# A change to a kernel

A Trainium2 kernel in raw Bass. Each change is traced through the code before it is run; then its result is given, and at the end why.

## The inputs

From the reference program:

~~~python
kernel_name = 'mk_xattn_ffn_d1_seqx_r2_d0a17a'
~~~

The reference program's inputs, by name, type and shape:

~~~text
x: float32 [4, 1024, 1024]
ctx_2048: float32 [4, 1024, 1024]
mask_Bx1xS2_ff0: float32 [4, 1, 1024]
L0_ffn_router_w: float32 [32, 1024]
L0_ffn_e_bias: float32 [32]
L0_ffn_W_gate: float32 [32, 1024, 512]
L0_ffn_W_up: float32 [32, 1024, 512]
L0_ffn_W_down: float32 [32, 512, 1024]
L0_ffn_shared_gate: float32 [1024, 1024]
L0_ffn_shared_up: float32 [1024, 1024]
L0_ffn_shared_down: float32 [1024, 1024]
~~~

## The kernel

This version passes the check below. Parts that the changes do not touch are left out, as marked.

~~~python
from contextlib import ExitStack
import numpy as np
import concourse.bass as bass
from concourse import mybir
ALU = mybir.AluOpType
ACT = mybir.ActivationFunctionType
AX = mybir.AxisListType
F32 = mybir.dt.float32
F16 = mybir.dt.float16
BF16 = mybir.dt.bfloat16
I32 = mybir.dt.int32
U32 = mybir.dt.uint32
P = 128
# ... lines 14 to 18 left out
X_SCALE = 2.0 ** 10
W_SCALE = 2.0 ** 4
H_SCALE = 2.0 ** -2
UP_PROJ = 1.0 / (X_SCALE * W_SCALE)
DOWN_PROJ = 1.0 / (H_SCALE * W_SCALE)
NO_SLOT = 1.0e6
ROUTED_SCALE = 2.5
def moe_kernel(nc, x, ctx_in, mask, router_t, e_bias, w_gate, w_up, w_down, sh_gate, sh_up, sh_down, out,
# ... lines 27 to 42 left out
    HALF = 512
# ... lines 44 to 47 left out
    with ExitStack() as stack:
        def sb(name, shape, dt):
            return stack.enter_context(nc.sbuf_tensor(name, shape, dt))
        def sem(name):
            return stack.enter_context(nc.semaphore(name))
        W = sb("W", [P, 49152], F16)
        BIG = sb("BIG", [P, 24576], BF16)
# ... lines 55 to 102 left out
        picks = sb("picks", [P, NT, E], BF16)
        cum = sb("cum", [P, E], F32)
        cumb = sb("cumb", [P, E], BF16)
        dest = sb("dest", [P, NT * TOPK], U32)
        payload = sb("payload", [P, NT * TOPK, 2], F32)
        tab = sb("tab", [HC, COLS, 2], F32)
        gidx = sb("gidx", [HC, COLS], U32)
        sidx = sb("sidx", [HC, COLS], U32)
        wts = sb("wts", [HC, COLS], F32)
        gix = sb("gix", [HC, 4], U32)
        six = sb("six", [HC, 4], U32)
        PS = [stack.enter_context(nc.psum_tensor(f"ps{i}", [P, 512], F32)) for i in range(8)]
        def wview(at, k, n):
            return W[:, at:at + k * n].rearrange("p (k n) -> p k n", k=k)
        SW = [[wview((2 * m + v) * 8192, 8, 1024) for v in range(2)] for m in range(3)]
        EW = [[[wview(b * 24576 + (2 * m + v) * 4096, KI if m == 2 else KD, D if m == 2 else I) for v in range(2)]
               for m in range(3)] for b in range(2)]
        p1_slot = [W[:, s * 8192:(s + 1) * 8192].bitcast(F32) for s in range(4)]
        sw_stage = [W[:, 32768 + 4096 * s:32768 + 4096 * (s + 1)].bitcast(F32) for s in range(4)]
        sd_stage = [BIG[:, 8192 + 4096 * s:8192 + 4096 * (s + 1)].bitcast(F32) for s in range(2)]
        ctx0 = [BIG[:, 8192 + 4096 * m:8192 + 4096 * (m + 1)].bitcast(F32) for m in range(4)]
        ctx_ring = [BIG[:, 16384 + 2048 * s:16384 + 2048 * (s + 1)].bitcast(F32) for s in range(2)]
        mask_sb = BIG[:, 20480:22528].bitcast(F32)
        M_main = BIG[:, 22528:24576].bitcast(F32)
        M_first = XT[:, 0:2048].bitcast(F32)
        ew_stage = [BIG[:, 4096 * m:4096 * (m + 1)].bitcast(F32) for m in range(6)]
        xbuf = [X[:, b * NT * D:(b + 1) * NT * D].rearrange("p (t d) -> p t d", t=NT) for b in range(2)]
        xn = [FR[:, j * D:(j + 1) * D] for j in range(NT)]
        xqT = FR[:, 2048:3072].bitcast(BF16).rearrange("p (k t) -> p k t", k=KD)
        xq = [FR[:, 3072 + 512 * j:3072 + 512 * (j + 1)].bitcast(BF16) for j in range(NT)]
        xT = [XT[:, v * KD * G:(v + 1) * KD * G].rearrange("p (k t) -> p k t", k=KD) for v in range(2)]
        hT = [HH[:, v * KS * G:(v + 1) * KS * G].rearrange("p (k t) -> p k t", k=KS) for v in range(2)]
        eT = [XT[:, v * KD * G:v * KD * G + KD * C].rearrange("p (k t) -> p k t", k=KD) for v in range(2)]
        ehT = [HH[:, v * KS * G:v * KS * G + KI * C].rearrange("p (k t) -> p k t", k=KI) for v in range(2)]
        sig = [SG[:, b * G:(b + 1) * G] for b in range(2)]
        h32 = [SG[:, (2 + b) * G:(3 + b) * G] for b in range(2)]
        gup = SG[:, 4 * G:5 * G]
        rw_f = SG[:, 0:KD * E].rearrange("p (k e) -> p k e", k=KD)
        zeros = HH[0:HC, :].bitcast(F32)
        slot_init = FR[0:E, 0:2 * C].rearrange("p (s w) -> p s w", s=C)
        ybuf = [X[0:HC, b * 2048:(b + 1) * 2048].rearrange("p (t d) -> p t d", t=2) for b in range(2)]
        xg = [FR[0:HC, b * 2048:(b + 1) * 2048].rearrange("p (t d) -> p t d", t=2) for b in range(2)]
        logit_ps = PS[2][0:2 * E, 0:G]
        score_ps = PS[3][:, 0:NT * E]
        pos_ps = PS[3][:, 64:64 + NT * E].rearrange("p (t e) -> p t e", t=NT)
        ld_small = sem("ld_small")
        ld_p1 = [sem(f"ld_p1_{s}") for s in range(4)]
        ld_c0 = [sem(f"ld_c0_{m}") for m in range(4)]
        ld_sw = [sem(f"ld_sw{s}") for s in range(6)]
        ld_x = [sem(f"ld_x{b}") for b in range(2)]
        ld_mask = sem("ld_mask")
        ld_ctx = [sem(f"ld_ctx{b}") for b in range(2)]
        ld_tab = sem("ld_tab")
        ld_ew = [sem(f"ld_ew{m}") for m in range(6)]
        ld_xg = [sem(f"ld_xg{b}") for b in range(2)]
        st_init = sem("st_init")
        st_xn = [sem(f"st_xn{j}") for j in range(NT)]
        st_out = [sem(f"st_out{b}") for b in range(2)]
        st_slot = sem("st_slot")
        st_y = [sem(f"st_y{b}") for b in range(2)]
        consts_ready = sem("consts_ready")
        pool_step = sem("pool_step")
        ve1_ready, rs1_ready, nb1_ready, ln1_done, p1_done = map(sem, ("ve1_ready", "rs1_ready", "nb1_ready", "ln1_done", "p1_done"))
        amax_ready, amax_all, scales_ready = map(sem, ("amax_ready", "amax_all", "scales_ready"))
        sw_hi, sw_lo, rw_hi, rw_lo = map(sem, ("sw_hi", "sw_lo", "rw_hi", "rw_lo"))
        pe_gu, pe_xq, pe_xa, pe_xt, pe_dn, pe_lg, pe_lt, pe_pos = map(
            sem, ("pe_gu", "pe_xq", "pe_xa", "pe_xt", "pe_dn", "pe_lg", "pe_lt", "pe_pos"))
        a_v, a_cv, a_xq, a_xn, a_xh, a_sig, a_hh, a_lg, a_sc = map(
            sem, ("a_v", "a_cv", "a_xq", "a_xn", "a_xh", "a_sig", "a_hh", "a_lg", "a_sc"))
        d_q, d_cq, d_x2, d_var, d_nb, d_xl, d_t, d_h, d_hl, d_out, d_picks, d_route, d_chain = map(
            sem, ("d_q", "d_cq", "d_x2", "d_var", "d_nb", "d_xl", "d_t", "d_h", "d_hl", "d_out", "d_picks",
                  "d_route", "d_chain"))
        p_xm, p_rs, p_carry = map(sem, ("p_xm", "p_rs", "p_carry"))
        x_gu, x_xt, x_dn, x_hi, x_lo, x_sig, x_hh, x_xh, x_y, x_t, x_h, x_hl, x_xl = map(
            sem, ("x_gu", "x_xt", "x_dn", "x_hi", "x_lo", "x_sig", "x_hh", "x_xh", "x_y", "x_t", "x_h", "x_hl", "x_xl"))
        def wait(eng, s, value):
            if isinstance(value, int) and value <= 0:
                return
            eng.wait_ge(s, value)
        def settle(eng):
            eng.wait_ge(consts_ready, 2)
        def carry(engine, col):
            return engine.tensor_tensor(expo[:, col:col + 1], expo[:, 0:1], expo[:, 0:1], ALU.add)
        class Chain:
            def __init__(self, eng, s):
                self.eng, self.s, self.before, self.n = eng, s, 0, 0
            def do(self, ins):
                ins.then_inc(self.s, 1)
                self.n += 1
            def sync(self):
                self.eng.wait_ge(self.s, self.before + self.n)
            def link(self, ins):
                self.do(ins)
                self.sync()
            def close(self):
                self.before, self.n = self.before + self.n, 0
        SW_PIECES = [(m, kh, ih) for ih in range(2) for m in range(2) for kh in range(2)]
        SW_PIECES += [(2, kh, nh) for nh in range(2) for kh in range(2)]
        sw_dram = [sh_gate, sh_up, sh_down]
        def sw_slot(n):
            return (n % 4, sw_stage[n % 4]) if n < 8 else (4 + n % 2, sd_stage[n % 2])
        def sw_uses(n):
            return n // 4 + 1 if n < 8 else (n - 8) // 2 + 1
        def rows(dram, start, count):
            return dram[bass.ds(start, count), :]
        block = stack.enter_context(nc.Block())
        @block.sync
        def _(sp):
            sp.dma_start(rw_f, router_t.rearrange("(k p) e -> p k e", p=P)).then_inc(ld_small, 16)
            sp.dma_start(bias_sb[:, :], e_bias.partition_broadcast(P)).then_inc(ld_small, 16)
            def p1_load(c):
                wait(sp, p1_done, c - 3)
                src, r = (x, c * CH * P) if c < XCHUNKS else (ctx_in, (c - XCHUNKS + 2) * CH * P)
                sp.dma_start(p1_slot[c % 4].rearrange("p (t d) -> p t d", t=CH),
                             src[r:r + CH * P, :].rearrange("(t p) d -> p t d", p=P)).then_inc(ld_p1[c % 4], 16)
            def sw_load(n):
                s, stage = sw_slot(n)
                if n < 8:
                    wait(sp, sw_lo, n - 3)
                elif n < 10:
                    wait(sp, d_cq, 2 * (n - 8) + 2)
                else:
                    wait(sp, sw_lo, n - 1)
                m, kh, ih = SW_PIECES[n]
                sp.dma_start(stage.rearrange("p (k i) -> p k i", k=4),
                             sw_dram[m][kh * 512:(kh + 1) * 512, ih * 512:(ih + 1) * 512]
                             .rearrange("(k p) i -> p k i", p=P)).then_inc(ld_sw[s], 16)
            def x_load(f, b):
                sp.dma_start(xbuf[b], rows(x, f * G, G).rearrange("(t p) d -> p t d", p=P)).then_inc(ld_x[b], 16)
            def mask_load(f):
                sp.dma_start(mask_sb, rows(mask, f >> 2, 1).squeeze(0).partition_broadcast(P)).then_inc(ld_mask, 16)
            for c in range(XCHUNKS):
                p1_load(c)
                if c == 3:
                    sp.wait_ge(consts_ready, 2)
                    sp.dma_start(out[T:T + C, :].rearrange("(t p) d -> p t d", p=HC),
                                 zeros.rearrange("p (t d) -> p t d", t=2)).then_inc(st_init, 16)
                    sp.dma_start(slot_dram.rearrange("(e s) w -> e s w", e=E), slot_init).then_inc(st_init, 16)
            x_load(0, 0)
            for c in range(XCHUNKS, XCHUNKS + CCHUNKS):
                p1_load(c)
            for m in range(4):
                sp.dma_start(ctx0[m].rearrange("p (t d) -> p t d", t=2),
                             ctx_in[m * 256:(m + 1) * 256, :].rearrange("(t p) d -> p t d", p=P)).then_inc(ld_c0[m], 16)
            for n in range(4):
                sw_load(n)
            sp.wait_ge(d_cq, 8)
            mask_load(0)
            for n in range(4, 12):
                sw_load(n)
            def xn_stores(f):
                for j in range(NT):
                    wait(sp, a_xn, 2 * f + j + 1)
                    sp.dma_start(rows(xn_dram, f * G + j * P, P), xn[j]).then_inc(st_xn[j], 16)
            def group(g, r, front=True, ctx_piece=True):
                if front:
                    wait(sp, st_out[1 - r], (g + r) * 16)
                    x_load(g + 1, 1 - r)
                    wait(sp, p_xm, 2 * g + 2)
                    mask_load(g + 1)
                if ctx_piece:
                    for j in range(2):
                        wait(sp, d_cq, 2 * g + 8 - 1 + j)
                        sp.dma_start(ctx_ring[j], rows(ctx_in, (2 * g + 8 + j) * P, P)).then_inc(ld_ctx[j], 16)
                if front:
                    xn_stores(g + 1)
                for j in range(NT):
                    wait(sp, d_out, 4 * g + 2 * j + 2)
                    sp.dma_start(rows(out, g * G + j * P, P), xbuf[r][:, j, :]).then_inc(st_out[r], 16)
            xn_stores(0)
            group(0, 0)
            group(1, 1)
            with sp.Fori(1, 6) as pair:
                group(pair * 2, 0)
                group(pair * 2 + 1, 1)
            for g in range(12, GROUPS - 1):
                group(g, g % 2, ctx_piece=False)
            def ew_load(e, m):
                if m < 4:
                    src = rows((w_gate, w_up)[m // 2], e * D + (m % 2) * 512, 512)
                    dst = ew_stage[m].rearrange("p (k i) -> p k i", k=4)
                else:
                    src = rows(w_down, e * I + (m % 2) * 256, 256)
                    dst = ew_stage[m].rearrange("p (k i) -> p k i", k=2)
                sp.dma_start(dst, src.rearrange("(k p) i -> p k i", p=P)).then_inc(ld_ew[m], 16)
            sp.wait_ge(pe_xa, 4 * GROUPS)
            sp.wait_ge(p_xm, 2 * GROUPS)
            for m in range(6):
                ew_load(0, m)
            sp.wait_ge(st_slot, 16 * NT * TOPK * GROUPS)
            with nc.allow_non_contiguous_dma(reason="the slot table is read once"):
                sp.dma_start(tab[:, :, :], slot_dram.rearrange("(c p) w -> p c w", p=HC)).then_inc(ld_tab, 16)
            group(GROUPS - 1, 1, front=False, ctx_piece=False)
            with sp.Fori(1, E) as e:
                for m in range(6):
                    wait(sp, x_lo, e * 6 + (m - 5))
                    ew_load(e, m)
            sp.wait_ge(st_y[0], 16 * E)
            sp.wait_ge(st_y[1], 16 * E)
        @block.gpsimd
        def _(pool):
# ... lines 304 to 334 left out
            def pool_carry(before):
                wait(pool, p_carry, before)
# ... lines 337 to 342 left out
            def rstd2(f):
                wait(pool, a_xn, 2 * f)
# ... lines 345 to 377 left out
            def cols(e):
                return bass.ds(e * 2, 2)
            def gather(e, b, step, carries):
                gp.tensor_copy(gix[:, 2 * b:2 * b + 2], gidx[:, cols(e)]).then_inc(pool_step, 1)
# ... lines 382 to 388 left out
            def scatter(e, b, step, carries):
                gp.tensor_copy(six[:, 2 * b:2 * b + 2], sidx[:, cols(e)]).then_inc(pool_step, 1)
# ... lines 391 to 406 left out
            def expert(e, b, more=True):
# ... lines 408 to 410 left out
                else:
                    wait(pool, st_y[1], e * 16)
# ... lines 413 to 423 left out
            expert(1, 1)
            with pool.Fori(1, E // 2 - 1) as pair:
                expert(pair * 2, 0)
                expert(pair * 2 + 1, 1)
            expert(E - 2, 0, more=False)
            expert(E - 1, 1, more=False)
            for b in range(2):
                pool.wait_ge(st_y[b], 16 * E)
        @block.scalar
        def _(act):
            ac = nc.scalar
            def split_hi(n):
                s, stage = sw_slot(n)
                act.wait_ge(ld_sw[s], 16 * sw_uses(n))
                if n == 0:
                    act.wait_ge(p1_done, XCHUNKS + CCHUNKS)
                if n == 8:
                    act.wait_ge(sw_lo, 8)
                m, kh, ih = SW_PIECES[n]
                ac.activation(SW[m][0][:, kh * 4:kh * 4 + 4, ih * 512:(ih + 1) * 512],
                              stage.rearrange("p (k i) -> p k i", k=4), ACT.Copy, scale=W_SCALE).then_inc(sw_hi, 1)
            act.wait_ge(ld_small, 32)
            ac.activation(rw[:, :, 0:E], rw_f, ACT.Copy, scale=W_SCALE).then_inc(rw_hi, 1)
            for c in range(XCHUNKS):
                act.wait_ge(nb1_ready, c + 1)
                for t in range(CH):
                    at = p1_slot[c % 4][:, t * D:(t + 1) * D]
                    n = c * CH + t
                    ins = ac.activation(at, at, ACT.Identity, bias=b1[:, n:n + 1], scale=a1[:, n:n + 1])
                ins.then_inc(ln1_done, 1)
            def x_scaled(f, b):
                settle(act)
                act.wait_ge(ld_x[b], 16 * (f // 2 + 1) if isinstance(f, int) else (f - b) * 8 + 16)
                for j in range(NT):
                    settle(act)
                    wait(act, st_xn[j], 16 * f)
                    wait(act, pe_xt, 4 * f)
                    n = 2 * f + j
                    ac.activation(xn[j], xbuf[b][:, j, :], ACT.Identity, bias=b1[:, bass.ds(n, 1)],
                                  scale=a1[:, bass.ds(n, 1)]).then_inc(a_v, 1)
            def ctx_scaled(view):
                ac.activation(view, view, ACT.Copy, scale=sc1[:, 6:7]).then_inc(a_cv, 1)
            def xq_evac(f):
                wait(act, pe_xa, 4 * f)
                for j in range(NT):
                    act.wait_ge(pe_xq, 2 * f + j + 1)
                    ac.activation(xqT[:, :, j * P:(j + 1) * P],
                                  PS[6 + j][:, :].bitcast(BF16).rearrange("p (k t) -> p k t", k=KD),
                                  ACT.Copy).then_inc(a_xq, 1)
            def ln2(f, b):
                for j in range(NT):
                    act.wait_ge(d_nb, 2 * f + j + 1)
                    ac.activation(xn[j], xbuf[b][:, j, :], ACT.Identity, bias=nb2[:, j:j + 1],
                                  scale=rs2[:, j:j + 1]).then_inc(a_xn, 1)
            def xt_hi(f):
                for j in range(NT):
                    for h in range(2):
                        act.wait_ge(pe_xt, 4 * f + 2 * j + h + 1)
                        ac.activation(xT[0][:, 4 * h:4 * h + 4, j * P:(j + 1) * P],
                                      PS[6 + h][:, :].rearrange("p (k t) -> p k t", k=4), ACT.Copy,
                                      scale=X_SCALE).then_inc(a_xh, 1)
            act.wait_ge(scales_ready, 1)
            act.wait_ge(st_init, 32)
            x_scaled(0, 0)
            xq_evac(0)
            act.wait_ge(scales_ready, 2)
            for m in range(4):
                for j in range(2):
                    ctx_scaled(ctx0[m][:, j * D:(j + 1) * D])
# ... lines 493 to 505 stand in the diff
                    act.wait_ge(d_h, 8 * g + ic + 1)
                    if ic == 0:
                        wait(act, pe_dn, 4 * g)
                    ac.activation(hT[0][:, ic, :], h32[ic % 2], ACT.Copy).then_inc(a_hh, 1)
                    if ic == 0:
                        act.wait_ge(pe_lg, g + 1)
                        ac.activation(lg[:, :], logit_ps, ACT.Copy, scale=UP_PROJ).then_inc(a_lg, 1)
                    if ic == 1:
                        act.wait_ge(pe_lt, g + 1)
                        wait(act, d_route, g)
                        ac.activation(s_sb[:, :, :], score_ps.rearrange("p (t e) -> p t e", t=NT),
                                      ACT.Sigmoid).then_inc(a_sc, 1)
                        if front:
                            x_scaled(g + 1, 1 - r)
                    if ctx_piece and ic in (3, 4):
# ... lines 521 to 525 left out
                if weights:
                    weights()
# ... lines 528 to 538 left out
            def ew_hi(e, b, m, first=False):
# ... lines 540 to 542 left out
                if not first:
                    wait(act, x_gu if m < 4 else x_dn, e * 4 - 4)
                stage = ew_stage[m]
                if m < 4:
                    dst = EW[b][m // 2][0][:, (m % 2) * 4:(m % 2) * 4 + 4, :]
                    stage = stage.rearrange("p (k i) -> p k i", k=4)
                else:
                    dst = EW[b][2][0][:, (m % 2) * 2:(m % 2) * 2 + 2, :]
                    stage = stage.rearrange("p (k i) -> p k i", k=2)
                ac.activation(dst, stage, ACT.Copy, scale=W_SCALE).then_inc(x_hi, 1)
            def et_hi(e):
                for s in range(3):
                    k = 3 if s < 2 else 2
                    act.wait_ge(x_xt, e * 3 + (s + 1))
                    ac.activation(eT[0][:, 3 * s:3 * s + k, :],
                                  PS[(2, 3, 6)[s]][:, 0:k * C].rearrange("p (k t) -> p k t", k=k), ACT.Copy,
                                  scale=X_SCALE).then_inc(x_xh, 1)
            group(GROUPS - 1, 1, front=False, ctx_piece=False,
                  weights=lambda: [ew_hi(0, 0, m, first=True) for m in range(6)])
# ... lines 562 to 565 left out
            def expert(e, b, more=True):
                for ic in range(KI):
                    act.wait_ge(x_gu, e * 4 + (ic + 1))
                    wait(act, x_t, e * 4 + (ic - 1 if ic > 1 else 0))
                    ac.activation(sig[ic % 2][:, 0:C], PS[ic % 2][:, 0:C], ACT.Sigmoid, scale=UP_PROJ).then_inc(x_sig, 1)
                    act.wait_ge(x_h, e * 4 + (ic + 1))
                    if ic == 0:
                        wait(act, x_dn, e * 4)
                    ac.activation(ehT[0][:, ic, :], h32[ic % 2][:, 0:C], ACT.Copy).then_inc(x_hh, 1)
# ... lines 575 to 578 left out
                for u in range(4):
# ... lines 580 to 583 left out
                    if u == 0:
                        wait(act, st_y[b], (e - b) * 16)
                    act.wait_ge(x_dn, e * 4 + (u + 1))
                    ac.activation(ybuf[b][:, blk, hf * HALF:(hf + 1) * HALF], PS[4 + u % 2][0:HC, :], ACT.Copy,
                                  scale=wts[:, bass.ds(e * 2 + blk, 1)]).then_inc(x_y, 1)
# ... lines 589 to 596 left out
        def _(dve):
# ... lines 598 to 601 left out
            ve.scalar_tensor_tensor(out=rw[:, :, E:2 * E], in0=rw_f, scalar=W_SCALE, in1=rw[:, :, 0:E],
# ... lines 603 to 609 left out
            for c in range(XCHUNKS):
                dve.wait_ge(ld_p1[c % 4], 16 * (c // 4 + 1))
                for t in range(CH):
                    for h in range(2):
                        ch.do(ve.bn_stats(st1[:, t, h, :], p1_slot[c % 4][:, t * D + h * HALF:t * D + (h + 1) * HALF]))
# ... lines 615 to 643 left out
            def x_round(f, j, scratch):
                dve.wait_ge(a_v, 2 * f + j + 1)
                wait(dve, pe_xq, 2 * f)
# ... lines 647 to 655 left out
                x_round(0, j, M_first)
            for c in range(XCHUNKS + 2, XCHUNKS + CCHUNKS):
                ctx_abs_max(c)
            for m in range(4):
                dve.wait_ge(ld_c0[m], 16)
                ch.do(abs_max(ctx0[m], XCHUNKS + CCHUNKS + m))
            ch.sync()
            dve.wait_ge(p1_done, XCHUNKS + CCHUNKS)
            ve.tensor_reduce(sc1[:, 4:5], amax[:, XCHUNKS:], AX.X, ALU.max).then_inc(amax_ready, 1)
            fp8_scale(1)
            ve.tensor_tensor(sc1[:, 9:10], sc1[:, 3:4], sc1[:, 7:8], ALU.mult).then_inc(scales_ready, 1)
            dve.wait_ge(scales_ready, 2)
            for m in range(4):
                for j in range(2):
                    dve.wait_ge(a_cv, 2 * m + j + 1)
                    n = 2 * m + j
                    fp8_round(ctx0[m][:, j * D:(j + 1) * D], M_first, BIG[:, n * D:(n + 1) * D]).then_inc(d_cq, 1)
            def split_lo(n):
                s, stage = sw_slot(n)
                m, kh, ih = SW_PIECES[n]
                dve.wait_ge(sw_hi, n + 1)
                cut = (slice(None), slice(kh * 4, kh * 4 + 4), slice(ih * 512, (ih + 1) * 512))
                ve.scalar_tensor_tensor(out=SW[m][1][cut], in0=stage.rearrange("p (k i) -> p k i", k=4),
                                        scalar=W_SCALE, in1=SW[m][0][cut], op0=ALU.mult,
                                        op1=ALU.subtract).then_inc(sw_lo, 1)
            def residual(f, b):
                for j in range(NT):
                    dve.wait_ge(p_xm, 2 * f + j + 1)
                    for h in range(2):
                        at = xbuf[b][:, j, h * HALF:(h + 1) * HALF]
                        dve.wait_ge(pe_xa, 4 * f + 2 * j + h + 1)
                        ve.scalar_tensor_tensor(out=at, in0=PS[2 + h][:, :], scalar=sc1[:, 9:10], in1=at,
                                                op0=ALU.mult, op1=ALU.add).then_inc(d_x2, 1)
                    dve.wait_ge(d_x2, 4 * f + 2 * j + 2)
                    for h in range(2):
                        ch.do(ve.bn_stats(st2[:, j, h, :], xbuf[b][:, j, h * HALF:(h + 1) * HALF]))
                    ch.sync()
                    carry(ve, 1)
                    ch.link(ve.bn_aggr(mv2[:, j, :], st2[:, j, :, :]))
                    ve.tensor_scalar(ve2[:, j:j + 1], mv2[:, j, 1:2], LN_EPS, None, ALU.add).then_inc(d_var, 1)
            def shift(f):
                for j in range(NT):
                    dve.wait_ge(p_rs, 2 * f + j + 1)
                    ve.scalar_tensor_tensor(out=nb2[:, j:j + 1], in0=mv2[:, j, 0:1], scalar=-1.0, in1=rs2[:, j:j + 1],
                                            op0=ALU.mult, op1=ALU.mult).then_inc(d_nb, 1)
            def xt_lo(f, j):
                for h in range(2):
                    dve.wait_ge(a_xh, 4 * f + 2 * j + h + 1)
                    ve.scalar_tensor_tensor(out=xT[1][:, 4 * h:4 * h + 4, j * P:(j + 1) * P],
                                            in0=PS[6 + h][:, :].rearrange("p (k t) -> p k t", k=4), scalar=X_SCALE,
                                            in1=xT[0][:, 4 * h:4 * h + 4, j * P:(j + 1) * P],
                                            op0=ALU.mult, op1=ALU.subtract).then_inc(d_xl, 1)
            for n in range(2):
                split_lo(n)
            residual(0, 0)
# ... lines 711 to 722 stand in the diff
                                         ALU.add))
                q = sc[:, :, :].rearrange("p t (g i) -> p (t g) i", i=EPG)
                ch.do(ve.tensor_tensor(g_a[:, :], q[:, :, 0], q[:, :, 1], ALU.max))
                ch.do(ve.tensor_tensor(g_b[:, :], q[:, :, 2], q[:, :, 3], ALU.max))
                ch.do(ve.tensor_tensor(g_c[:, :], q[:, :, 0], q[:, :, 1], ALU.add))
                ch.do(ve.tensor_tensor(g_d[:, :], q[:, :, 2], q[:, :, 3], ALU.add))
                ch.sync()
                ch.do(ve.tensor_tensor(g_a[:, :], g_a[:, :], g_b[:, :], ALU.add))
                ch.do(ve.tensor_tensor(g_c[:, :], g_c[:, :], g_d[:, :], ALU.max))
                ch.sync()
                ch.do(ve.tensor_tensor(g_a[:, :], g_a[:, :], g_c[:, :], ALU.max))
                ga = g_a[:, :].rearrange("p (t g) -> p t g", t=NT)
                ch.sync()
                carry(ve, 1)
                for j in range(NT):
# ... lines 738 to 777 left out
            def route_slots(g):
# ... lines 779 to 787 left out
                wait(dve, st_slot, g * (16 * NT * TOPK))
                ch.do(ve.tensor_tensor(dest[:, :].rearrange("p (t k) -> p t k", t=NT), r_pos[:, :, :], r_ge[:, :, :],
                                       ALU.add))
                ch.do(ve.tensor_scalar(payload[:, :, 1].rearrange("p (t k) -> p t k", t=NT), r_w[:, :, :],
                                       ROUTED_SCALE, None, ALU.mult))
                ch.do(ve.tensor_copy(payload[:, :, 0].rearrange("p (t k) -> p t k", t=NT),
                                     tokid[:, :].unsqueeze(2).to_broadcast([P, NT, TOPK])))
                ch.link(ve.tensor_tensor(cum[:, :], cum[:, :], picks[:, 1, :], ALU.add))
                ch.do(ve.tensor_scalar(tokid[:, :], tokid[:, :], float(G), None, ALU.add))
                ch.do(ve.tensor_copy(cumb[:, :], cum[:, :]))
                ch.sync()
                ve.tensor_copy(sc1[:, 10:11], sc1[:, 9:10]).then_inc(d_route, 1)
            def add_shared(g, r, u):
                j, h = u // 2, u % 2
                at = xbuf[r][:, j, h * HALF:(h + 1) * HALF]
                dve.wait_ge(pe_dn, 4 * g + u + 1)
                ve.scalar_tensor_tensor(out=at, in0=PS[4 + u % 2][:, :], scalar=DOWN_PROJ, in1=at, op0=ALU.mult,
# ... lines 805 to 810 stand in the diff
                    ve.scalar_tensor_tensor(out=gup, in0=bank[:, G:2 * G], scalar=H_SCALE * UP_PROJ * UP_PROJ,
                                            in1=sig[ic % 2], op0=ALU.mult, op1=ALU.mult).then_inc(d_t, 1)
                    dve.wait_ge(d_t, n + 1)
                    wait(dve, a_hh, 8 * g + (ic - 1 if ic > 1 else 0))
                    ve.tensor_tensor(h32[ic % 2], gup, bank[:, 0:G], ALU.mult).then_inc(d_h, 1)
                    if ic == 1:
                        route_picks(g)
                    if front and ic in (2, 3):
                        x_round(g + 1, ic - 2, M_main)
                    if ctx_piece and ic in (4, 5):
                        j = ic - 4
                        dve.wait_ge(a_cv, 2 * g + 8 + j + 1)
                        tile = (2 * g + 8 + j) & 15
                        wait(dve, pe_xa, 4 * g + 4)
                        fp8_round(ctx_ring[j], M_main, BIG[:, bass.ds(tile * D, D)]).then_inc(d_cq, 1)
# ... lines 826 to 832 left out
                if weights:
                    weights(0)
                add_shared(g, r, 0)
                if weights:
                    weights(1)
# ... lines 838 to 840 left out
                if weights:
                    weights(2)
# ... lines 843 to 845 left out
                if weights:
                    weights(3)
# ... lines 848 to 859 left out
            def ew_lo(e, b, m):
                dve.wait_ge(x_hi, e * 6 + (m + 1))
                stage = ew_stage[m]
                k = 4 if m < 4 else 2
                src = stage.rearrange("p (k i) -> p k i", k=k)
                cut = (slice(None), slice((m % 2) * k, (m % 2) * k + k), slice(None))
                hi, lo = EW[b][m // 2]
                ve.scalar_tensor_tensor(out=lo[cut], in0=src, scalar=W_SCALE, in1=hi[cut], op0=ALU.mult,
# ... lines 868 to 876 left out
            for g in range(12, GROUPS):
                last = g == GROUPS - 1
                group(g, g % 2, front=not last, ctx_piece=False,
                      weights=(lambda n: ew_lo(0, 0, n)) if last else None)
            ew_lo(0, 0, 4)
            et_lo(0)
            def expert(e, b, more=True):
                for ic in range(KI):
# ... lines 885 to 889 left out
                    wait(dve, x_hh, e * 4 + (ic - 1 if ic > 1 else 0))
                    ve.tensor_tensor(h32[ic % 2][:, 0:C], gup[:, 0:C], bank[:, 0:C], ALU.mult).then_inc(x_h, 1)
                    dve.wait_ge(x_hh, e * 4 + (ic + 1))
                    ve.tensor_tensor(ehT[1][:, ic, :], h32[ic % 2][:, 0:C], ehT[0][:, ic, :],
                                     ALU.subtract).then_inc(x_hl, 1)
                    if ic == 0:
                        ew_lo(e, b, 5)
                    elif more and ic < 3:
# ... lines 898 to 900 left out
                    for m in range(2, 5):
                        ew_lo(e + 1, 1 - b, m)
            expert(0, 0)
            expert(1, 1)
            with dve.Fori(1, E // 2 - 1) as pair:
                expert(pair * 2, 0)
                expert(pair * 2 + 1, 1)
            expert(E - 2, 0)
            expert(E - 1, 1, more=False)
        @block.tensor
        def _(pe):
            te = nc.tensor
            def product(out_ps, weights, data, chunks, cols):
                (whi, wlo), (xhi, xlo) = weights, data
                steps = [(a, b, k) for k in range(chunks) for a, b in ((whi, xhi), (whi, xlo), (wlo, xhi))]
# ... lines 916 to 925 stand in the diff
                wait(pe, d_xl, 4 * f)
                for j in range(NT):
                    pe.wait_ge(d_q, 2 * f + j + 1)
                    bank = PS[6 + j][:, :].bitcast(BF16)
                    for k in range(KD):
                        ins = te.transpose(bank[:, k * P:(k + 1) * P], xq[j][:, k * P:(k + 1) * P], identb[:, :])
                    ins.then_inc(pe_xq, 1)
            def cross(f):
                batch = f >> 2
                pe.wait_ge(d_cq, batch * 8 + 8)
                wait(pe, a_lg, f)
                wait(pe, d_route, f)
                for j in range(NT):
                    pe.wait_ge(a_xq, 2 * f + j + 1)
                    for h in range(2):
                        if j:
                            pe.wait_ge(d_x2, 4 * f + h + 1)
                        for k in range(KD):
                            ctx_at = (batch & 1) * (8 * D) + (k * D + h * HALF)
                            ins = te.matmul(PS[2 + h][:, :], xqT[:, k, j * P:(j + 1) * P], BIG[:, bass.ds(ctx_at, HALF)],
                                            start=k == 0, stop=k == KD - 1)
                        ins.then_inc(pe_xa, 1)
            def xt_transpose(f, j):
                pe.wait_ge(a_xn, 2 * f + j + 1)
                for h in range(2):
                    if j == 0:
                        pe.wait_ge(a_xq, 2 * f + h + 1)
                    else:
                        pe.wait_ge(d_xl, 4 * f + h + 1)
                    for k in range(4):
                        ins = te.transpose(PS[6 + h][:, k * P:(k + 1) * P], xn[j][:, (4 * h + k) * P:(4 * h + k + 1) * P],
                                           identf[:, :])
                    ins.then_inc(pe_xt, 1)
# ... lines 959 to 964 stand in the diff
                    product(PS[ic % 2][:, G:2 * G], SW[1], xT, KD, cols).then_inc(pe_gu, 1)
                    if ic == 0:
                        pe.wait_ge(d_x2, 4 * g + 4)
                        for k in range(KD):
                            for v in range(2):
                                ins = te.matmul(logit_ps, rw[:, k, :], xT[v][:, k, :], start=k + v == 0,
                                                stop=k == KD - 1 and v == 1)
                        ins.then_inc(pe_lg, 1)
                    if ic == 1:
                        pe.wait_ge(a_lg, g + 1)
                        for j in range(NT):
                            ins = te.matmul(score_ps[:, j * E:(j + 1) * E], lg[:, j * P:(j + 1) * P], sel[:, :],
                                            start=True, stop=True)
                        ins.then_inc(pe_lt, 1)
                    if ic == 5:
                        pe.wait_ge(d_picks, g + 1)
                        pe.wait_ge(a_sc, g + 1)
                        wait(pe, d_route, g)
                        te.matmul(pos_ps[:, 0, :], tri[:, :], picks[:, 0, :], start=True, stop=False)
                        te.matmul(pos_ps[:, 0, :], ones[:, :], cumb[:, :], start=False, stop=True)
                        te.matmul(pos_ps[:, 1, :], tri[:, :], picks[:, 1, :], start=True, stop=False)
                        te.matmul(pos_ps[:, 1, :], ones[:, :], picks[:, 0, :], start=False, stop=False)
                        te.matmul(pos_ps[:, 1, :], ones[:, :], cumb[:, :], start=False, stop=True).then_inc(pe_pos, 1)
                    if front and ic == 6:
                        xq_transpose(g + 1)
                if front:
                    cross(g + 1)
                pe.wait_ge(d_hl, 8 * g + 8)
                for u in range(4):
                    j, h = u // 2, u % 2
# ... lines 995 to 1000 stand in the diff
            xq_transpose(0)
            cross(0)
# ... lines 1003 to 1009 stand in the diff
                group(pair * 2, 0)
                group(pair * 2 + 1, 1)
            for g in range(12, GROUPS):
                group(g, g % 2, front=g < GROUPS - 1)
            def et_transpose(e, b):
                pe.wait_ge(ld_xg[b], (e - b) * 16 + 32)
                for s in range(3):
                    for k in range(3 if s < 2 else 2):
                        for blk in range(2):
                            kk = 3 * s + k
                            ins = te.transpose(PS[(2, 3, 6)[s]][:, k * C + blk * HC:k * C + (blk + 1) * HC],
                                               xg[b][:, blk, kk * P:(kk + 1) * P], identf[0:HC, 0:HC])
                    ins.then_inc(x_xt, 1)
            pe.wait_ge(a_lg, GROUPS)
            pe.wait_ge(d_route, GROUPS)
            et_transpose(0, 0)
            pe.wait_ge(d_h, 8 * GROUPS)
            pe.wait_ge(d_out, 4 * GROUPS)
            def expert(e, b, more=True):
                pe.wait_ge(x_lo, e * 6 + 4)
                pe.wait_ge(x_xl, e * 3 + 3)
                for ic in range(KI):
                    wait(pe, x_h, e * 4 + (ic - 1 if ic > 1 else 0))
                    cols = slice(ic * P, (ic + 1) * P)
                    product(PS[ic % 2][:, 0:C], EW[b][0], eT, KD, cols)
                    product(PS[ic % 2][:, G:G + C], EW[b][1], eT, KD, cols).then_inc(x_gu, 1)
# ... lines 1036 to 1047 stand in the diff
                expert(pair * 2, 0)
                expert(pair * 2 + 1, 1)
            expert(E - 2, 0)
            expert(E - 1, 1, more=False)
GROUP_STEPS = 62
def kernel(**inputs):
    import concourse.bacc as bacc
    from concourse.bass_utils import run_bass_kernel_spmd
    a = {k: np.asarray(v) for k, v in inputs.items()}
    T, D = 4096, 1024
    data = {
        "x": a["x"].reshape(T, D),
        "ctx_in": a["ctx_2048"].reshape(T, D),
        "mask": a["mask_Bx1xS2_ff0"].reshape(4, D),
        "router_t": a["L0_ffn_router_w"].T,
        "e_bias": a["L0_ffn_e_bias"],
# ... lines 1064 to 1082 left out
~~~

## The check

Each version is built for the chip and then run in the instruction-level simulator with its race detector on. The run must end, and the outputs must be finite and agree with the reference within bounds. A version can fail by a data race, a semaphore race, a deadlock, NaN or inf, wrong values, a read of memory that it has not written, or a refusal by the build. The simulator fills memory that was never written with NaN and refuses most reads of bytes that still belong to an earlier tile.

## Change 1, to the kernel above

~~~diff
--- before.py
+++ after.py
@@ -493,13 +493,11 @@
             for n in range(4):
                 split_hi(n)
             ln2(0, 0)
-            for n in range(4, 8):
-                split_hi(n)
             xt_hi(0)
-            for n in range(8, 12):
-                split_hi(n)
             def group(g, r, front=True, ctx_piece=True, weights=None):
                 for ic in range(KS):
+                    if isinstance(g, int) and g == 0:
+                        split_hi(4 + ic)
                     act.wait_ge(pe_gu, 8 * g + ic + 1)
                     wait(act, d_t, 8 * g + (ic - 1 if ic > 1 else 0))
                     ac.activation(sig[ic % 2], PS[ic % 2][:, 0:G], ACT.Sigmoid, scale=UP_PROJ).then_inc(a_sig, 1)
@@ -711,12 +709,8 @@
             for n in range(2, 4):
                 split_lo(n)
             shift(0)
-            for n in range(4, 8):
-                split_lo(n)
             xt_lo(0, 0)
             xt_lo(0, 1)
-            for n in range(8, 12):
-                split_lo(n)
             def route_picks(g):
                 dve.wait_ge(a_sc, g + 1)
                 ch.link(ve.tensor_tensor(sc[:, :, :], s_sb[:, :, :], bias_sb[:, :].unsqueeze(1).to_broadcast([P, NT, E]),
@@ -805,6 +799,8 @@
                                         op1=ALU.add).then_inc(d_out, 1)
             def group(g, r, front=True, ctx_piece=True, weights=None):
                 for ic in range(KS):
+                    if isinstance(g, int) and g == 0:
+                        split_lo(4 + ic)
                     n = 8 * g + ic
                     bank = PS[ic % 2]
                     dve.wait_ge(a_sig, n + 1)
@@ -916,10 +912,12 @@
                 for n, (a, b, k) in enumerate(steps):
                     ins = te.matmul(out_ps, a[:, k, cols], b[:, k, :], start=n == 0, stop=n == len(steps) - 1)
                 return ins
-            def down(out_ps, acts, weights, chunks, toks, cols):
+            def down(out_ps, acts, weights, chunks, toks, cols, last_chunk=None):
                 (hhi, hlo), (whi, wlo) = acts, weights
                 steps = [(a, b, k) for k in range(chunks) for a, b in ((hhi, whi), (hhi, wlo), (hlo, whi))]
                 for n, (a, b, k) in enumerate(steps):
+                    if last_chunk and n == 3 * (chunks - 1):
+                        pe.wait_ge(*last_chunk)
                     ins = te.matmul(out_ps, a[:, k, toks], b[:, k, cols], start=n == 0, stop=n == len(steps) - 1)
                 return ins
             def xq_transpose(f):
@@ -959,6 +957,8 @@
             def group(g, r, front=True):
                 pe.wait_ge(d_xl, 4 * g + 4)
                 for ic in range(KS):
+                    if isinstance(g, int) and g == 0 and ic % 4 == 0:
+                        pe.wait_ge(sw_lo, ic + 4)
                     wait(pe, d_h, 8 * g + (ic - 1 if ic > 1 else 0))
                     cols = slice(ic * P, (ic + 1) * P)
                     product(PS[ic % 2][:, 0:G], SW[0], xT, KD, cols)
@@ -995,6 +995,8 @@
                     wait(pe, d_out, 4 * g + (u - 1 if u > 1 else 0))
                     if front and u in (2, 3):
                         xt_transpose(g + 1, u - 2)
+                    if isinstance(g, int) and g == 0 and u == 0:
+                        pe.wait_ge(sw_lo, 12)
                     down(PS[4 + u % 2][:, :], hT, SW[2], KS, slice(j * P, (j + 1) * P),
                          slice(h * HALF, (h + 1) * HALF)).then_inc(pe_dn, 1)
             pe.wait_ge(consts_ready, 2)
@@ -1003,7 +1005,6 @@
             xt_transpose(0, 0)
             xt_transpose(0, 1)
             pe.wait_ge(rw_lo, 1)
-            pe.wait_ge(sw_lo, 12)
             group(0, 0)
             group(1, 1)
             with pe.Fori(1, 6) as pair:
@@ -1036,12 +1037,13 @@
                 if more:
                     et_transpose(e + 1, 1 - b)
                 pe.wait_ge(x_lo, e * 6 + 6)
-                pe.wait_ge(x_hl, e * 4 + 4)
+                pe.wait_ge(x_hl, e * 4 + 3)
                 for u in range(4):
                     blk, h = u // 2, u % 2
                     wait(pe, x_y, e * 4 + (u - 1 if u > 1 else 0))
                     down(PS[4 + u % 2][0:HC, :], ehT, EW[b][2], KI, slice(blk * HC, (blk + 1) * HC),
-                         slice(h * HALF, (h + 1) * HALF)).then_inc(x_dn, 1)
+                         slice(h * HALF, (h + 1) * HALF),
+                         last_chunk=(x_hl, e * 4 + 4) if u == 0 else None).then_inc(x_dn, 1)
             expert(0, 0)
             expert(1, 1)
             with pe.Fori(1, E // 2 - 1) as pair:
~~~

### Trace

1. The hunks, in order.
- ACT prologue: `split_hi(4..11)` leaves the prologue. In group 0 each trip `ic` now begins with `split_hi(4 + ic)`. It touches SW, the stages, `ld_sw`, `sw_hi` and `sw_lo`.
- DVE prologue: `split_lo(4..11)` is removed.
- DVE group: `split_lo(4 + ic)` opens each trip of group 0. It increments `sw_lo`.
- PE `down`: new argument `last_chunk`, a wait placed before step 3*(chunks-1).
- PE group: `sw_lo >= ic + 4` at ic 0 and 4 of group 0.
- PE down part: `sw_lo >= 12` at u = 0 of group 0.
- PE prologue: the wait `sw_lo, 12` before `group(0, 0)` is removed.
- PE expert: `x_hl` wait lowered from e*4+4 to e*4+3, with e*4+4 passed as `last_chunk` at u = 0.
- The sync-engine program is unchanged.

2. Piece coverage on PE. `SW_PIECES` gives n 0..3 = gate/up, columns 0..511; n 4..7 = gate/up, columns 512..1023; n 8, 9 = down, columns 0..511; n 10, 11 = down, columns 512..1023. KS is 8 (counts 8*g). Trips ic 0..3 read columns 0..511 after `sw_lo >= 4`; trips 4..7 read 512..1023 after `sw_lo >= 8`. All down products follow `sw_lo >= 12`. The removed wait is therefore replaced for every weight read.

3. ACT writes of SW[0] and SW[1], columns 512 and up, run while PE reads columns 0..511. Do they touch? `[:, kh*4:kh*4+4, 512:1024]` and `cols` up to 512 are disjoint elements. `split_hi(8)` writes SW[2][0], which begins at W column 32768, where `sw_stage` also lies. `if n == 8: act.wait_ge(sw_lo, 8)` remains, so all four stages have been consumed by then. No overlap there.

4. Which loads feed the moved splits, and when does SP issue them? `sw_load(n)`, run for n 4..11 before anything else in the group traffic:
- n = 4..7 wait for `sw_lo` 1..4, which the DVE prologue supplies (`split_lo(0..3)`).
- n = 8, 9 wait for `d_cq` 2 and 4; these come from the context rounds before the splits.
- n = 10 takes the last branch, `wait(sp, sw_lo, n - 1)`: `sw_lo >= 9`.
- n = 11: `sw_lo >= 10`.

After that loop SP runs `xn_stores(0)` and then `group(0, 0)`, whose front does `x_load(g + 1, 1 - r)` = `x_load(1, 1)`. So SP issues neither the xn stores of block 0 nor the load of x block 1 until `sw_lo` has reached 10.

5. Who raises `sw_lo` to 9 and 10 now? Only `split_lo(8)` and `split_lo(9)` on DVE, at trips ic = 4 and ic = 5 of group 0. Each begins with `dve.wait_ge(sw_hi, n + 1)`, that is 9 and 10. `sw_hi` 9 comes from `split_hi(8)` on ACT, at ACT's trip ic = 4. In the old text both ran in the prologues, ahead of group 0.

6. Does ACT reach trip ic = 4 without SP's later work? Running ACT by hand with g = 0:
- ic = 0: `split_hi(4)` (loaded), wait `pe_gu` 1, sigmoid, `d_h` 1, copy to hT, `pe_lg` 1, logits. PE trip 0 needs only `sw_lo` 4, `d_xl` 4 and `d_x2` 4, so this trip ends.
- ic = 1: `split_hi(5)`, sigmoid, copy, `pe_lt` 1, score sigmoid. Then `if front: x_scaled(g + 1, 1 - r)` = `x_scaled(1, 1)`.
- `x_scaled(1, 1)`: `act.wait_ge(ld_x[b], 16 * (f // 2 + 1))` is `ld_x[1] >= 16`. It also has `wait(act, st_xn[j], 16 * f)`, `st_xn >= 16`.

`ld_x[1]` rises by `x_load(·, 1)` in the sync program; the first such load is the one in SP's `group(0, 0)`. `st_xn` 16 needs `xn_stores(0)`. Both lie behind `sw_load(10)` and `sw_load(11)` on SP.

7. Could anything break that ring?
- SP at `sw_load(10)`: waits `sw_lo >= 9`.
- DVE `split_lo(8)`: waits `sw_hi >= 9`.
- ACT `split_hi(8)`: behind `x_scaled(1, 1)` in ACT's own program.
- ACT `x_scaled(1, 1)`: waits `ld_x[1] >= 16`, from SP behind `sw_load(10)`.

The Trainium skill's architecture page gives each engine its own instruction stream and program counter, meeting only through semaphores, so a blocked ACT or SP wait does not let later work of that stream pass. An early x load would meet only the `ld_x[1]` wait, not `st_xn`, and SP's only one before the weights is `x_load(0, 0)`, which raises `ld_x[0]`. ACT's call lines for group 0 are left out; PE's and SP's calls are `group(0, 0)` with front left at True, and SP's next x block must be scaled somewhere in that front. The `sw_lo` count when all stops: ACT has done `split_hi` 0..5, so `sw_lo` can be at most 6, below 9. The ring is closed on every schedule.

8. The same move in BIG, briefly. `sd_stage[0]` is BIG columns 8192..12287, used by pieces 8 and 10. DVE at ic = 4 writes context tile 8: `tile = (2 * g + 8 + j) & 15` = 8, BIG columns 8192..9215, with no wait on load 10. Piece 10 is split at ic = 6. That would clash between the load and the round, but it sits at ic = 4, past the stop at ACT's ic = 1, since DVE needs `a_sig` from ACT for trips 2 and up.

9. The expert hunk. KI is 4 (counts e*4), giving 12 steps; the new wait falls before n = 9, the first step of chunk 3. Chunks 0..2 need `x_hl` e*4+3, which is held before u = 0. `x_hl` follows `x_hh` for the same chunk on DVE, so the hi half is covered as well. For u = 1..3 the wait has already been passed on the same engine. This part holds.

10. Weighing. The column order and the PE waits are sound, and so is the expert split. The sync program still places the loads of pieces 10 and 11 before the x load of block 1, while ACT now places the splits that free their stage after the use of that block. That cycle is met on every schedule in trip ic = 1 of group 0. The BIG overlap in step 8 lies behind it. The forecast is that execution stops with SP, ACT, DVE and PE waiting on each other.

Verdict before the run: it deadlocks (chance of passing: 3 in 100).

### Result

The version deadlocked.

~~~text
DeadlockException: Deadlock detected!
simulate(): machine quiescent with 7 timeline(s) still parked — deadlock:
  Core 0: SP waits for DVE, DVE waits for ACT, ACT waits for SP.
  The program has branches, so an instruction said to be still to come may never run.
  Core 0: SP is stuck at I-105 (DMACopy, kernel.py:227): sw_lo (Sem148) is 6 and must be >= 9. DVE I-2692 (TensorScalarPtr, kernel.py:676) would add 1, but DVE is stuck at it; 5 more instructions would add to it.
  Core 0: DVE is stuck at I-2692 (TensorScalarPtr, kernel.py:676): sw_hi (Sem147) is 6 and must be >= 7. ACT I-1153 (Activation, kernel.py:443) would add 1, but comes 5 instructions after I-1145, where ACT is stuck; 5 more instructions would add to it.
  Core 0: ACT is stuck at I-1145 (EventSemaphore, just before kernel.py:462): ld_x1 (Sem116) is 0 and must be >= 16. SP I-112 (DMACopy, kernel.py:231) would add 16, but comes 4 instructions after I-105, where SP is stuck; 3 more instructions would add to it.
  Core 0: PL is stuck at I-470 (EventSemaphore, just before kernel.py:342): ld_mask (Sem117) is 16 and must be >= 32. SP I-114 (DMACopy, kernel.py:233) would add 16, but comes 5 instructions after I-105, where SP is stuck; 6 more instructions would add to it.
  Core 0: PE is stuck at I-5230 (EventSemaphore, just before kernel.py:913): sw_lo (Sem148) is 6 and must be >= 8. DVE I-2692 (TensorScalarPtr, kernel.py:676) would add 1, but DVE is stuck at it; 5 more instructions would add to it.
~~~

## Trying a fix

Steps 5 to 7 found this ring: SP I-105 holds `sw_load(10)` at `sw_lo` 6 of 9, ACT I-1145 holds `x_scaled(1, 1)` at `ld_x1` 0 of 16, and DVE I-2692 holds `split_lo(6)` at `sw_hi` 6 of 7. PE and PL wait behind it.

~~~diff
--- before.py
+++ after.py
@@ -497,6 +497,7 @@
             def group(g, r, front=True, ctx_piece=True, weights=None):
                 for ic in range(KS):
-                    if isinstance(g, int) and g == 0:
-                        split_hi(4 + ic)
+                    if isinstance(g, int) and g == 0 and ic < 2:
+                        for n in range(4 + 4 * ic, 8 + 4 * ic):
+                            split_hi(n)
                     act.wait_ge(pe_gu, 8 * g + ic + 1)
                     wait(act, d_t, 8 * g + (ic - 1 if ic > 1 else 0))
@@ -800,6 +801,7 @@
             def group(g, r, front=True, ctx_piece=True, weights=None):
                 for ic in range(KS):
-                    if isinstance(g, int) and g == 0:
-                        split_lo(4 + ic)
+                    if isinstance(g, int) and g == 0 and ic < 2:
+                        for n in range(4 + 4 * ic, 8 + 4 * ic):
+                            split_lo(n)
                     n = 8 * g + ic
                     bank = PS[ic % 2]
~~~

Pieces 4 to 7 are split in trip 0 and 8 to 11 in trip 1, before ACT's `x_scaled(1, 1)`. Trip 0 needs only `sw_lo` 4 on PE, and `split_lo(8)` and `split_lo(9)` release SP's last two weight loads. The last piece also leaves BIG before context tile 8 is rounded at trip 4, which closes step 8's clash. The risks left are an ordering once supplied by PE's removed wait, and the expert hunk, which has not yet run. Chance of passing: 88 in 100.

The patched version passed the check.

The run confirms that the ring is gone and that the reordered splits raise no race or wrong value; the patched version was not run on a chip. The patch cures the fault. It gives up the change's spread of one piece per trip: four are split in each of trips 0 and 1, none in trips 2 to 7. PE's staged weight waits stay. The expert hunk ran only with the rest, so it is not proven alone.

## Why change 1 failed

The rule that decides the case is in the code and the message: each queue takes its waits in order, and this ring has no outside increment. In the earlier kernel all twelve splits stood in the prologues of ACT and DVE, ahead of the use of x block 1. A chip would hang too; the Trainium skill's hang page lists unsatisfiable semaphore waits as a cause (not run there).

The trace in hindsight. The forecast was right. Steps 4 to 7 decided it, and the count of 6 in step 7 is the printed one. Step 7's "DVE `split_lo(8)`: waits `sw_hi >= 9`" holds as a link of the ring, but DVE stops earlier, at `split_lo(6)`, waiting for 7. Step 8's "That would clash" is likely unreachable: the tile 8 round needs `a_cv` 9, whose context load stands behind `sw_load(11)`, needing `sw_lo` 10 from trip 5, so a second ring comes first (not run; ACT's context lines are left out). The patched version has neither ring, since ACT and DVE each run their last splits at the head of their own trip 1. Step 10's "SP, ACT, DVE and PE waiting on each other" is too wide: PE only hangs off the three-engine ring, and Pool is parked too.

To carry over. When work that frees a staging buffer moves later on its engines, list what the loading queue issues behind its wait for that buffer, and check that the moved work does not itself come after a use of one of those items.
